# A change to a kernel

A Trainium2 kernel in raw Bass. Each change is traced through the code before it is run; then its result is given, and at the end why.

## The inputs

From the reference program:

~~~python
kernel_name = 'mk_gnn_preln_d4_gnn_r32_3507f9'
~~~

The reference program's inputs, by name, type and shape:

~~~text
x: float32 [3125, 256]
src: int32 [50000]
dst: int32 [50000]
edge_weight: float32 [50000]
edge_weight_n2: float32 [50000]
L0_gnn_W1: float32 [256, 512]
L0_gnn_b1: float32 [512]
L0_gnn_g1: float32 [512]
L0_gnn_bt1: float32 [512]
L0_gnn_W2: float32 [512, 256]
L0_gnn_b2: float32 [256]
L0_gnn_g2: float32 [256]
L0_gnn_bt2: float32 [256]
L0_gnn_eps_gin: float32 []
L1_gnn_gamma: float32 [256]
L1_gnn_beta: float32 [256]
L1_gnn_W_in: float32 [256, 256]
L1_gnn_b_in: float32 [256]
L1_gnn_W_out: float32 [256, 256]
L1_gnn_b_out: float32 [256]
L1_gnn_W_x2i: float32 [512, 512]
L1_gnn_b_x2i: float32 [512]
L1_gnn_W_h2h: float32 [256, 512]
L2_gnn_eps: float32 [1]
L2_gnn_W1: float32 [256, 256]
L2_gnn_b1: float32 [256]
L2_gnn_g1: float32 [256]
L2_gnn_be1: float32 [256]
L2_gnn_W2: float32 [256, 256]
L2_gnn_b2: float32 [256]
L2_gnn_g2: float32 [256]
L2_gnn_be2: float32 [256]
L3_gnn_W1: float32 [512, 512]
L3_gnn_b1: float32 [512]
L3_gnn_W2: float32 [512, 256]
L3_gnn_b2: float32 [256]
~~~

## The kernel

This version passes the check below. Parts that the changes do not touch are left out, as marked.

~~~python
import concourse.bass as bass
from concourse import mybir
from contextlib import ExitStack
P = 128
N = 3125
D = 256
E = 50000
EP = 125
EC = E // EP
NB = -(-N // P)
LAST = N - (NB - 1) * P
NP = NB * P
SP_IT = 5
CH_IT = 2 * SP_IT
# ... lines 15 to 21 stand in the diff
NT = -(-N // W)
LN_EPS = 1e-5
# ... lines 24 to 26 left out
SPLIT = 5
# ... lines 28 to 32 left out
PARTS = FIELDS - 2
assert PIT * COLS == EC
# ... lines 35 to 40 stand in the diff
FOLD_AT = 8
TU = 3
GTILES = -(-UNITS // TU)
assert UNITS * UNIT == NP and 2 * UNITS < ITERS and 2 * UNIT <= 512 and TU * UNIT <= 512
def rows(t):
    return LAST if t == NB - 1 else P
def width(n):
    return min(W, N - n * W)
def cols(n):
    return slice(n * W, n * W + width(n))
def ended_by(n):
    return [t for t in range(NB) if (t * P + rows(t) - 1) // W == n]
def groups_by(n):
    return [g for g in range(NB // GROUP) if ((g + 1) * GROUP * P - 1) // (TU * UNIT) == n]
def units(n):
    return slice(n * TU, min((n + 1) * TU, UNITS))
def unit_cols(n):
# ... lines 58 to 70 stand in the diff
        def sb(name, shape, dt):
            return ctx.enter_context(nc.sbuf_tensor(name, shape, dt))
        def sem(name):
# ... lines 74 to 84 stand in the diff
        Tm = Hm[:, 0:NB * D].rearrange("p (t f) -> p t f", t=NB)
        g0 = NB * D
        rowsbuf = Hm[:, g0:g0 + CH_IT * D].rearrange("p (c f) -> p c f", c=CH_IT)
        w0 = g0 + CH_IT * D
        Win = Hm[:, w0:w0 + 512].rearrange("p (k n) -> p k n", k=2)
        Wout = Hm[:, w0 + 512:w0 + 1024].rearrange("p (k n) -> p k n", k=2)
# ... lines 91 to 97 stand in the diff
        W1c = Wm[:, 0:512].rearrange("p (k n) -> p k n", k=2)
# ... lines 99 to 114 stand in the diff
        lnr = sb("lnr", [P, NB], f32)
        lnb = sb("lnb", [P, NB], f32)
# ... lines 117 to 165 left out
        part = [acc[:, 3 * NP + k * 4 * CHUNKS:3 * NP + (k + 1) * 4 * CHUNKS].rearrange("p (c r) -> p c r", r=4)
# ... lines 167 to 169 left out
        TTu = [TTm[:, k * N:k * N + NP] for k in range(2)]
        WT = [Hm[:, q * 512:(q + 1) * 512].rearrange("p (m n) -> p m n", m=2) for q in range(2)]
# ... lines 172 to 188 stand in the diff
                        ("L1_gnn_b_in", 2), ("L1_gnn_b_out", 2), ("L1_gnn_b_x2i", 4),
                        ("L2_gnn_b1", 2), ("L2_gnn_g1", 2), ("L2_gnn_be1", 2), ("L2_gnn_b2", 2),
# ... lines 191 to 193 left out
        eps_col = {0: at, 2: at + 1}
        NVEC = len(VCOL) + 2
# ... lines 196 to 208 stand in the diff
        w_loaded = sems("w_loaded", 4)
        b1_loaded = sem("b1_loaded")
        consts = sem("consts")
        stages_begun = sem("stages_begun")
# ... lines 213 to 226 left out
        merged = sem("merged")
        rec_loaded = sem("rec_loaded")
        filled = sems("filled", 8)
        emptied = sems("emptied", 8)
# ... lines 231 to 233 left out
        normed = sem("normed")
# ... lines 235 to 240 left out
        landed = sems("landed", SP_IT)
        hot = sem("hot")
        summed = sem("summed")
        added = sem("added")
        sums_clear = sem("sums_clear")
        last_clear = sem("last_clear")
# ... lines 247 to 250 left out
        u_ready = sem("u_ready")
        deg_stored = sem("deg_stored")
        rdeg_ready = sem("rdeg_ready")
        deg_loaded = sem("deg_loaded")
        parked = sem("parked")
# ... lines 256 to 266 stand in the diff
        out_stored = sem("out_stored")
        fills = [0] * 8
        jobs = {}
        def plan(stage, count, banks=range(8)):
            banks = list(banks)
            jobs[stage] = []
            for k in range(count):
                b = banks[k % len(banks)]
                fills[b] += 1
                jobs[stage].append((b, fills[b]))
# ... lines 277 to 283 left out
        plan("down0", 2 * NT)
        plan("back0", NB)
# ... lines 286 to 291 stand in the diff
        plan("up2", 2 * NT)
        plan("down2", 2 * NT)
# ... lines 294 to 301 left out
        def wait_filled(eng, stage, k):
            b, c = jobs[stage][k]
            eng.wait_ge(filled[b], c)
            return ps[b]
        def wait_emptied(eng, stage, k):
            b, c = jobs[stage][k]
            eng.wait_ge(emptied[b], c)
        def bank(stage, k):
            return jobs[stage][k][0]
        def block_starts(eng, o, row, first, count):
            at = row * CH_IT + first
            return nc.values_load_multi_w_load_instructions(
                blk_tab[o][:, ds(at, count)], engines=[eng], min_val=0, max_val=(NB - 1) * P,
                skip_runtime_bounds_check_because="a count of blocks times their nodes")[1]
        def iterations(eng, n, body, first=0):
            with eng.Fori(n * ITERS + first, (n + 1) * ITERS - 1) as i:
                body(i, False)
            body((n + 1) * ITERS - 1, True)
        def ahead(i, j, d, last):
            if j + d < SP_IT:
                return i, j + d
# ... lines 323 to 329 stand in the diff
            def edge_view(name):
                return a[name].rearrange("(p c) -> p c", p=EP)
# ... lines 332 to 335 left out
            nfull = NB - 1
# ... lines 337 to 355 left out
            def store_table(layer):
# ... lines 357 to 362 left out
                sp.dma_start(table[nfull * P:N, :], Tm[0:LAST, nfull, :]).then_inc(tab_written, 16)
            store_table(0)
            for k in range(SPLIT):
                sp.wait_ge(sc_done[k], 16 * (EC // SPLIT))
                sp.dma_start(recs[1][:, :, :] if k == 0 else part[k - 1],
                             recs_dram[k].rearrange("(p c) r -> p c r", p=P)).then_inc(rec_loaded, 16)
# ... lines 369 to 384 stand in the diff
            weight(W1c, "L2_gnn_W1", w_loaded[2])
            weight(W2c, "L2_gnn_W2", w_loaded[2])
            weight(W2e, "L3_gnn_W2", w_loaded[3])
            store_table(2)
# ... lines 389 to 410 stand in the diff
                for t in range(gidx * GROUP, (gidx + 1) * GROUP):
                    wait_emptied(sp, "back3", t)
                t0, t1 = gidx * GROUP, (gidx + 1) * GROUP
                full = min(t1, nfull)
                sp.dma_start(out[t0 * P:full * P, :].rearrange("(t p) f -> p t f", p=P),
                             xt[:, t0:full, :]).then_inc(out_stored, 16)
            sp.dma_start(out[nfull * P:N, :], xt[0:LAST, nfull, :]).then_inc(out_stored, 16)
            sp.wait_ge(out_stored, 16 * (NB // GROUP + 1))
        @block.gpsimd
        def _(pool):
# ... lines 421 to 428 left out
            nc.gpsimd.memset(zero16, 0.0).then_inc(consts, 1)
            nc.gpsimd.iota(iota_hi, [[1, CHUNKS]], base=0, channel_multiplier=0,
                           allow_small_or_imprecise_dtypes=True).then_inc(consts, 1)
            nc.gpsimd.iota(iota_lo, [[1, P]], base=0, channel_multiplier=0,
                           allow_small_or_imprecise_dtypes=True).then_inc(consts, 1)
            pool.wait_ge(consts, 9)
            nc.gpsimd.affine_select(out=ident[:, :], in_=ident[:, :], compare_op=ALU.not_equal, fill=1.0, base=0,
# ... lines 436 to 442 stand in the diff
                    pool.wait_ge(sc_staged[q], i + 1)
                    pool.sem_inc(stages_begun, 1)
                    for k in range(SC):
                        s = q * SC + k
                        if not isinstance(i, int) or s >= SPLIT:
                            pool.wait_ge(sc_done[k % SPLIT], 16 * (2 * q + k // SPLIT) + i * (32 * SC // SPLIT))
                            pool.sem_inc(stages_begun, 1)
# ... lines 450 to 453 left out
            def gather_pair(i, j, src, dst):
                pool.wait_ge(staged, i * SP_IT + j + 1)
                pool.sem_inc(stages_begun, 1)
                for c in (2 * j, 2 * j + 1):
                    pool.indirect_dma_start(
                        out=dst[:, c, :], out_offset=None, in_=src,
                        in_offset=bass.IndirectOffsetOnAxis(ap=stg_idx[:, c:c + 1], axis=0)
                    ).then_inc(landed[j], 16)
            def gathers(n, src, dst, first=0):
                with pool.Fori(n * ITERS + first, (n + 1) * ITERS) as i:
                    for j in range(SP_IT):
                        gather_pair(i, j, src, dst)
# ... lines 466 to 469 left out
            def all_filled(st):
                b, c = jobs[st][-1]
                pool.wait_ge(filled[b], c)
# ... lines 473 to 495 left out
            table_ready(2)
# ... lines 497 to 512 stand in the diff
                uses = 2 * SC // SPLIT
# ... lines 514 to 518 left out
                nc.scalar.copy(sst_rec[:, q * SC:(q + 1) * SC, :], erec[:, ds(c0, SC), :]).then_inc(sc_staged[q], 1)
# ... lines 520 to 557 left out
            def stage_pair(i, n, j):
                act.wait_ge(summed, i * CH_IT + 2 * j + 2)
                c0 = (i - n * ITERS) * CH_IT + 2 * j
                o = PASSES[n][0]
                nc.scalar.copy(stg_lw[:, 2 * j:2 * j + 2, :], recs[o][:, ds(c0, 2), 1:4])
                nc.scalar.copy(stg_idx[:, 2 * j:2 * j + 2], recs[o][:, ds(c0, 2), 0]).then_inc(staged, 1)
# ... lines 564 to 571 left out
            def take_products(st, bias, dst, nf):
                for n in range(NT):
                    for f in range(nf):
                        src = wait_filled(act, st, n * nf + f)
                        nc.scalar.activation(dst[:, f, cols(n)], src[:, 0:width(n)], ACT.Identity, bias=v(bias, f),
                                             scale=1.0).then_inc(emptied[bank(st, n * nf + f)], 1)
            def bn_deviation(k, nf):
                act.wait_ge(bn_var, k)
                nc.scalar.activation(bA[:, 0:nf], bmv[:, 0:nf, 1], ACT.Sqrt, bias=epst[:, 0:1],
                                     scale=1.0).then_inc(bn_std, 1)
                act.wait_ge(bn_ready, k)
            def scale_tiles(dst, nf, func):
                for n in range(NT):
# ... lines 585 to 591 stand in the diff
            stage_half(0, 1)
# ... lines 593 to 596 left out
            act.wait_ge(zero_filled, 16 * SPLIT)
# ... lines 598 to 636 left out
            last.then_inc(emptied[bank("turn1", 2)], 1)
            for q in range(2):
                with act.Fori(ITERS + FOLD_AT + 1 + q, ITERS + FOLD_AT + 2 + q) as i:
                    stage_iteration(i, 1)
                for k in range(2):
                    src = wait_filled(act, "fold1", 3 * q + k)
                    nc.scalar.activation(fold[q][:, k, :], src[:, :], ACT.Copy,
# ... lines 644 to 651 stand in the diff
                src = ps[5 + half][:, 0:2 * UNIT].rearrange("p (f n) -> p f n", f=2)
# ... lines 653 to 656 left out
                nc.scalar.copy(dst, src).then_inc(gates_kept, 1)
# ... lines 658 to 687 left out
            def take_q(t):
                src = wait_filled(act, "q3", t)
                if t >= QS:
                    act.wait_ge(q_stored[t % QS], 16 * (t // QS))
                nc.scalar.copy(qst[0:rows(t), t % QS, :], src[0:rows(t), :]).then_inc(emptied[bank("q3", t)], 1)
            for g in range(len(TG) + 1):
                if g < len(TG):
                    take_transpose(3, g)
# ... lines 696 to 735 stand in the diff
            def link(ins):
                nstep[0] += 1
                ins.then_inc(vstep, 1)
                dve.wait_ge(vstep, nstep[0])
# ... lines 740 to 838 left out
            def add_back(st, t):
                r = rows(t)
                src = wait_filled(dve, st, t)
                V.tensor_tensor(xt[0:r, t, :], xt[0:r, t, :], src[0:r, 0:D], ALU.add).then_inc(
                    emptied[bank(st, t)], 1)
# ... lines 844 to 851 left out
            def make_hot(i, j, wcol):
                dve.wait_ge(staged, i * SP_IT + j + 1)
                for c in (2 * j, 2 * j + 1):
                    if wcol is None:
                        last = V.tensor_scalar(oh[:, c, :], iota1[:, :], stg_lw[:, c, 0:1], None, ALU.is_equal)
                    else:
                        last = V.tensor_scalar(oh[:, c, :], iota1[:, :], stg_lw[:, c, 0:1], stg_lw[:, c, wcol:wcol + 1],
                                               ALU.is_equal, ALU.mult)
                last.then_inc(hot, 1)
            def add_chunk(i, c, dst, block0, slots):
                dve.wait_ge(summed, i * CH_IT + c + 1 + CH_IT)
                dve.wait_ge(added, i * CH_IT + c + SB)
                at = dst[:, 0:slots, ds(block0, P)]
                src = sum_bank(c)[:, 0:slots * P].rearrange("p (k n) -> p k n", k=slots)
                V.tensor_tensor(at, at, src, ALU.add).then_inc(added, 1)
# ... lines 867 to 922 left out
            def take_order():
# ... lines 924 to 929 left out
                V.tensor_tensor(recs[0][:, :, 2], recs[0][:, :, 2], p[4], ALU.add).then_inc(rec0_ready, 1)
            dve.sem_inc(added, SB)
            dve.sem_inc(joined, 2)
# ... lines 933 to 938 stand in the diff
            sort(1)
# ... lines 940 to 954 left out
            dve.wait_ge(sums_clear, 1)
            for k in range(SPLIT):
# ... lines 957 to 966 stand in the diff
                for f in range(2):
                    k = n * 2 + f
                    src = wait_filled(dve, "down0", k)
                    V.scalar_tensor_tensor(U[:, f, cols(n)], src[:, 0:width(n)], v("L0_gnn_b2", f), TT[:, f, cols(n)],
                                           ALU.add, ALU.add).then_inc(emptied[bank("down0", k)], 1)
                if n >= 1:
                    stats_of_tile("down0", U, 2, n - 1)
            link(stats_of_tile("down0", U, 2, NT - 1))
# ... lines 975 to 980 stand in the diff
                    last = V.bn_stats(bst[:, f, n, :], TT[:, f, cols(n)])
# ... lines 982 to 1016 left out
            V.tensor_tensor(W1e[:, 0:2, :], W1e[:, 0:2, :], W1e[:, 2:4, :], ALU.subtract).then_inc(wdiff, 1)
            stats_of("up2", H, 2)
            bn_scale(4, 2, "L2_gnn_g1", "L2_gnn_be1")
            stats_of("down2", U, 2)
# ... lines 1021 to 1034 stand in the diff
                    src = wait_filled(dve, "p3", t)
                    if t >= PFS:
                        dve.wait_ge(p_ready, t - PFS + 1)
# ... lines 1038 to 1090 stand in the diff
            def take_bank(st, k):
                b, c = jobs[st][k]
                if c > 1:
                    pe.wait_ge(emptied[b], c - 1)
                return ps[b]
            def done(ins, st, k):
                ins.then_inc(filled[bank(st, k)], 1)
# ... lines 1098 to 1150 left out
            def sum_pass(n, first=0, end=ITERS):
                with pe.Fori(n * ITERS + first, n * ITERS + end) as i:
                    for j in range(SP_IT):
                        sum_pair(i, j)
# ... lines 1155 to 1167 left out
            def down(st, w, nk, a0):
                for n in range(NT):
# ... lines 1170 to 1176 stand in the diff
            chunk_table(1, 0)
            counts(0, 2)
# ... lines 1179 to 1221 left out
            for q in range(2):
# ... lines 1223 to 1225 left out
                for k in range(3):
                    dst = take_bank("fold1", 3 * q + k)
                    for m in range(2):
                        if k < 2:
                            last = mm(dst[:, :], WT[q][:, m, k * P:(k + 1) * P], Wx2i[:, 2 * q + m, :],
                                      start=(m == 0), stop=(m == 1))
                        else:
# ... lines 1233 to 1243 stand in the diff
                    if j == 0:
# ... lines 1245 to 1298 left out
            for t in range(NB):
                rows_product("p3", t, 0)
# ... lines 1301 to 1349 stand in the diff
                back("back3", u_ready, lambda n: GTILES + 2 * (n + 1), ended_by(n - 1))
# ... lines 1351 to 1374 left out
~~~

## The check

Each version is built for the chip and then run in the instruction-level simulator with its race detector on. The run must end, and the outputs must be finite and agree with the reference within bounds. A version can fail by a data race, a semaphore race, a deadlock, NaN or inf, wrong values, a read of memory that it has not written, or a refusal by the build. The simulator fills memory that was never written with NaN and refuses most reads of bytes that still belong to an earlier tile. The race detector takes semaphore waits and drains, with what follows from them, as order. Queue order serves between TensorE's matmuls and transposes, except in the row-tile case below; on another engine it does not order a compute instruction's write after an earlier compute instruction's read, whatever the distance. It also counts as data races, when nothing orders them, two engines on one PSUM bank and 32-partition quadrant, reads included; two matmuls from different row tiles of one tiling mode into one bank and quadrant; and two Pool instructions in which different Q7 cores both read or both write the same 16 partitions, the cores being counted from each operand's start partition. A wait on an engine's compute instruction covers its earlier compute instructions. Most reads of SBUF or PSUM bytes last written under another tensor's name are refused, padding included.

## Change 1, to the kernel above

~~~diff
--- before.py
+++ after.py
@@ -15,7 +15,7 @@
 ITERS = -(-(E + NB * (P - 1)) // (P * CH_IT))
 CHUNKS = ITERS * CH_IT
 SB = 5
-assert CH_IT % SB == 0 and EP * EC == E
+assert CH_IT % SB == 0 and EP * EC == E and CHUNKS % (2 * CH_IT) == 0 and CHUNKS % 4 == 0
 LEAD = 2
 HID = 512
 W = 448
@@ -35,6 +35,10 @@
 MID = N // 2
 Q_FIRST = 16
 PFS = 3
+MKS = 2
+BODY = 2 * CH_IT
+PAIRS = CHUNKS // 2
+Q4 = 4
 GROUP = 5
 UNIT = 160
 UNITS = NP // UNIT
@@ -58,13 +62,14 @@
     return slice(n * TU * UNIT, min((n + 1) * TU * UNIT, NP))
 def gnn_kernel(nc, a, out):
     f32, bf16, f16, i32 = mybir.dt.float32, mybir.dt.bfloat16, mybir.dt.float16, mybir.dt.int32
+    f32r = mybir.dt.float32r
     ALU, ACT, AX = mybir.AluOpType, mybir.ActivationFunctionType, mybir.AxisListType
     ds = bass.ds
     table = nc.dram_tensor("table", [N, D], f32).ap()
     qtable = nc.dram_tensor("qtable", [N, HID], f32).ap()
     xpark = nc.dram_tensor("xpark", [N, D], f32).ap()
     degrow = nc.dram_tensor("degrow", [1, N], f32).ap()
-    rdegrow = nc.dram_tensor("rdegrow", [1, N], f32).ap()
+    loc_dram = nc.dram_tensor("loc_dram", [CHUNKS, P], bf16).ap()
     recs_dram = [nc.dram_tensor(f"recs_{k}", [P * CHUNKS, 4], f32).ap() for k in range(SPLIT)]
     ctx = ExitStack()
     with ctx:
@@ -74,11 +79,17 @@
             return ctx.enter_context(nc.semaphore(name))
         def sems(name, n):
             return [sem(f"{name}{k}") for k in range(n)]
-        x = sb("x", [P, NB * D], f32)
+        with ExitStack() as early:
+            acc = early.enter_context(nc.sbuf_tensor("acc", [P, 2 * 3 * NP], f32))
+            x = early.enter_context(nc.sbuf_tensor("x", [P, NB * D], f32))
+            rec1 = early.enter_context(nc.sbuf_tensor("rec1", [P, CHUNKS, 4], f32))
+        PT = sb("PT", [P, NB, 2, HID], f32r)
+        ohT = sb("ohT", [P, CH_IT, P], f32r)
+        rec1_rest = sb("rec1_rest", [P, 4 * CHUNKS - CH_IT * P], f32)
+        PTf = PT[:, :, :, :].rearrange("p b r f -> p (b r f)")
         xt = x[:, :].rearrange("p (t f) -> p t f", t=NB)
         TTm = sb("TT", [P, N + NP], f32)
         TT = TTm[:, 0:2 * N].rearrange("p (k n) -> p k n", k=2)
-        acc = sb("acc", [P, 2 * 3 * NP], f32)
         sums = [acc[:, o * 3 * NP:(o + 1) * 3 * NP].rearrange("p (k n) -> p k n", k=3) for o in range(2)]
         Hm = sb("H", [P, 4 * NP + 260], f32)
         H = Hm[:, 0:4 * NP].rearrange("p (k n) -> p k n", k=4)
@@ -91,7 +102,7 @@
         Wx2i = Hm[:, w0 + 1024:w0 + 3072].rearrange("p (k n) -> p k n", k=4)
         Wh2h = Hm[:, w0 + 3072:w0 + 4096].rearrange("p (k n) -> p k n", k=2)
         W1e = Hm[:, w0:w0 + 2048].rearrange("p (k n) -> p k n", k=4)
-        recs = [sb(f"rec{o}", [P, CHUNKS, 4], f32) for o in range(2)]
+        recs = [sb("rec0", [P, CHUNKS, 4], f32), rec1]
         Wm = sb("Wm", [P, 2048], f32)
         W1a = Wm[:, 0:1024].rearrange("p (k n) -> p k n", k=2)
         W2a = Wm[:, 1024:2048].rearrange("p (k n) -> p k n", k=4)
@@ -99,16 +110,22 @@
         W2c = Wm[:, 512:1024].rearrange("p (k n) -> p k n", k=2)
         W2e = Wm[:, 1024:2048].rearrange("p (k n) -> p k n", k=4)
         b1bc = Wm[:, 0:HID]
+        b2bc = Wm[:, HID:HID + D]
         oh = sb("oh", [P, CH_IT, P], f32)
         iota1 = sb("iota1", [P, P], f32)
         ident = sb("ident", [P, P], f32)
         identb = sb("identb", [P, P], bf16)
         ones = sb("ones", [P, P], f32)
         stg_idx = sb("stg_idx", [P, CH_IT], i32)
+        stg_row = sb("stg_row", [P, BODY], i32)
+        stg_loc = sb("stg_loc", [P, BODY], f32)
+        node_col = sb("node_col", [P, 1], f32)
         stg_lw = sb("stg_lw", [P, CH_IT, 3], f32)
         blk_tabs = sb("blk_tabs", [64, CHUNKS], i32)
         blk_tab = [blk_tabs[32 * o:32 * o + 1, :] for o in range(2)]
-        rdeg_sq = sb("rdeg_sq", [EP, N // EP], f32)
+        deg_col = sb("deg_col", [P, NB], f32)
+        rdeg_col = sb("rdeg_col", [P, NB], f32)
+        full_col = sb("full_col", [P, NB], f32)
         vec = sb("vec", [P, 48], f32)
         lnst = sb("lnst", [P, 2 * GROUP, 6], f32)
         lnmv = sb("lnmv", [P, NB, 2], f32)
@@ -172,17 +189,16 @@
         fold = [Wm[:, q * 1024:(q + 1) * 1024].rearrange("p (k n) -> p k n", k=2) for q in range(2)]
         fold_row = [w[0:1, :, :].rearrange("p k n -> p (k n)") for w in (Win, Wout)]
         U = sums[0]
-        PT = acc[:, 0:NB * 3 * HID // 2].bitcast(bf16).rearrange("p (b r f) -> p b r f", b=NB, r=3)
-        PTf = acc[:, 0:NB * 3 * HID // 2].bitcast(bf16)
-        hbuf = x[:, 0:CH_IT * HID].rearrange("p (c f) -> p c f", c=CH_IT)
-        pf = [recs[1][:, :, :].rearrange("p c r -> p (c r)")[:, q * HID:(q + 1) * HID] for q in range(PFS)]
+        hbuf = TTm[:, 0:CH_IT * HID].rearrange("p (c f) -> p c f", c=CH_IT)
+        row_of = CH_IT * P // 2
+        loc_row = [m[:, at:at + row_of].bitcast(bf16) for m, at in ((TTm, CH_IT * HID), (Wm, 0))]
+        assert CH_IT * HID + row_of <= N + NP
+        pf = [rec1[:, :, :].rearrange("p c r -> p (c r)")[:, q * HID:(q + 1) * HID] for q in range(PFS)]
+        top = [oh[:, :, :].rearrange("p c n -> p (c n)")[:, q * HID:(q + 1) * HID] for q in range(MKS)]
         qst = rowsbuf.rearrange("p c f -> p (c f)").rearrange("p (q f) -> p q f", f=HID)
         QS = 5
-        ohb = oh[:, :, :].rearrange("p c n -> p (c n)").bitcast(bf16).rearrange("p (c n h) -> p c n h", n=P, h=2)
-        ohT = recs[1][:, :, :].rearrange("p c r -> p (c r)")[:, 0:CH_IT * P // 2].bitcast(bf16).rearrange(
-            "p (c n) -> p c n", n=P)
-        deg = TT[:, 0, :]
-        rdeg = TT[:, 1, :]
+        LQ = CHUNKS // Q4
+        locs = Hm[0:LQ, 0:CHUNKS * P // LQ // 2].bitcast(bf16).rearrange("p (q n) -> p q n", q=Q4)
         VCOL, at = {}, 0
         for name, n in (("L0_gnn_b1", 4), ("L0_gnn_g1", 4), ("L0_gnn_bt1", 4), ("L0_gnn_b2", 2),
                         ("L0_gnn_g2", 2), ("L0_gnn_bt2", 2), ("L1_gnn_gamma", 2), ("L1_gnn_beta", 2),
@@ -196,13 +212,15 @@
         def v(name, k=None):
             o, n = VCOL[name]
             return vec[:, o:o + n] if k is None else vec[:, o + k:o + k + 1]
-        ps = [ctx.enter_context(nc.psum_tensor(f"ps{b}", [P, 512], f32)) for b in range(8)]
-        flip_bank = ps[SB + 2][:, 0:P].bitcast(bf16).rearrange("p (c n) -> p c n", n=P)
-        def spread_bank(c):
-            return ps[SB + c % 2][:, :]
+        psum = ctx.enter_context(nc.psum_tensor("psum", [P, 8 * 512], f32))
+        ps = [psum[:, b * 512:(b + 1) * 512] for b in range(8)]
+        def spread_banks(g):
+            return psum[:, (4 + 2 * (g % 2)) * 512:(6 + 2 * (g % 2)) * 512].rearrange("p (c f) -> p c f", c=2)
+        def hidden_bank(c):
+            return ps[c % 4]
         def sum_bank(c):
             return ps[c % SB][:, :]
-        CONSTS = 12
+        CONSTS = 13
         edges_loaded = sem("edges_loaded")
         x_loaded = sem("x_loaded")
         vec_loaded = sem("vec_loaded")
@@ -256,11 +274,19 @@
         unparked = sem("unparked")
         q_stored = sems("q_stored", QS)
         wdiff = sem("wdiff")
-        p_sum = sem("p_sum")
+        p_made = sem("p_made")
+        p_top = sem("p_top")
         p_hi = sem("p_hi")
         p_ready = sem("p_ready")
-        flipped = sem("flipped")
-        flip_copied = sem("flip_copied")
+        x_full = sem("x_full")
+        locs_ready = sem("locs_ready")
+        locs_stored = sem("locs_stored")
+        row_loaded = sems("row_loaded", 2)
+        staged4 = sem("staged4")
+        turned = sem("turned")
+        rose = sem("rose")
+        near = sem("near")
+        hot4 = sem("hot4")
         spread = sem("spread")
         joined = sem("joined")
         relued = sem("relued")
@@ -286,6 +312,7 @@
         plan("T1", 2 * len(TG))
         plan("turn1", 3, (5, 6, 7))
         plan("fold1", 6, (5, 6, 7))
+        plan("locs1", 1, (5,))
         plan("gates1", 4 * GTILES, range(4))
         plan("back1", NB, range(4, 8))
         plan("T2", 2 * len(TG))
@@ -323,7 +350,7 @@
             return None if last else (i + 1, j + d - SP_IT)
         PASSES = [(0, None, 0), (0, 1, 0), (1, 2, 1), (1, 1, 0), (0, None, 0)]
         ORDER = ["count1", "table1", "count0", "table0", "T0", "up0", "down0", "back0", "T1", "turn1", "fold1",
-                 "gates1", "back1", "T2", "up2", "down2", "back2", "T3", "q3", "p3", "down3", "back3"]
+                 "locs1", "gates1", "back1", "T2", "up2", "down2", "back2", "T3", "q3", "p3", "down3", "back3"]
         block = ctx.enter_context(nc.Block())
         @block.sync
         def _(sp):
@@ -369,16 +396,20 @@
             sp.wait_ge(added, CHUNKS + SB)
             sp.dma_start(degrow, sums[0][0:1, 2, 0:N]).then_inc(deg_stored, 16)
             sp.wait_ge(deg_stored, 16)
-            sp.dma_start(rdeg_sq[:, :], degrow.rearrange("o (p c) -> (o p) c", p=EP)).then_inc(deg_loaded, 16)
+            with nc.allow_non_contiguous_dma(reason="a degree for each partition"):
+                sp.dma_start(deg_col[:, 0:nfull], degrow[:, 0:nfull * P].rearrange("o (t p) -> p (o t)", p=P)).then_inc(
+                    deg_loaded, 16)
+                sp.dma_start(deg_col[0:LAST, nfull:NB], degrow[:, nfull * P:N].rearrange("o n -> n o")).then_inc(
+                    deg_loaded, 16)
             b, c = jobs["down0"][-1]
             sp.wait_ge(filled[b], c)
             weight(Win, "L1_gnn_W_in", w_loaded[1])
             weight(Wout, "L1_gnn_W_out", w_loaded[1])
             weight(Wx2i, "L1_gnn_W_x2i", w_loaded[1])
             weight(Wh2h, "L1_gnn_W_h2h", w_loaded[1])
-            sp.wait_ge(rdeg_ready, 2)
-            sp.dma_start(rdegrow.rearrange("o (p c) -> (o p) c", p=EP), rdeg_sq[:, :]).then_inc(deg_stored, 16)
             store_table(1)
+            sp.wait_ge(locs_ready, 1)
+            sp.dma_start(loc_dram.rearrange("(q p) n -> p q n", q=Q4), locs).then_inc(locs_stored, 16)
             for k in range(1, 5):
                 b, c = jobs["gates1"][-k]
                 sp.wait_ge(filled[b], c)
@@ -389,22 +420,30 @@
             weight(W1e, "L3_gnn_W1", w_loaded[3])
             b, c = jobs["down2"][-1]
             sp.wait_ge(filled[b], c)
-            sp.dma_start(b1bc, a["L3_gnn_b1"].rearrange("(o n) -> o n", o=1).to_broadcast([P, HID])).then_inc(
-                b1_loaded, 16)
-            sp.wait_ge(normed, 4 * NB)
+            for dst, name, n in ((b1bc, "L3_gnn_b1", HID), (b2bc, "L3_gnn_b2", D)):
+                sp.dma_start(dst, a[name].rearrange("(o n) -> o n", o=1).to_broadcast([P, n])).then_inc(b1_loaded, 16)
+            for t in range(NB):
+                wait_emptied(sp, "q3", t)
+                sp.dma_start(qtable[t * P:t * P + rows(t), :], qst[0:rows(t), t % QS, :]).then_inc(q_stored[t % QS], 16)
+            sp.wait_ge(x_full, NB)
             main, tail = tiles(xpark)
             sp.dma_start(main, xt[:, 0:nfull, :]).then_inc(parked, 16)
             sp.dma_start(tail, xt[0:LAST, nfull, :]).then_inc(parked, 16)
-            for t in range(NB):
-                wait_emptied(sp, "q3", t)
-                sp.dma_start(qtable[t * P:t * P + rows(t), :], qst[0:rows(t), t % QS, :]).then_inc(q_stored[t % QS], 16)
             b, c = jobs["p3"][-1]
             sp.wait_ge(filled[b], c)
-            sp.wait_ge(deg_stored, 32)
-            sp.dma_start(deg, degrow.to_broadcast([P, N])).then_inc(deg_loaded, 16)
-            sp.dma_start(rdeg, rdegrow.to_broadcast([P, N])).then_inc(deg_loaded, 16)
+            sp.wait_ge(locs_stored, 16)
+            def load_row(i, q):
+                sp.dma_start(loc_row[q], loc_dram[ds(i * CH_IT, CH_IT), :].rearrange("c n -> (c n)").rearrange(
+                    "(o n) -> o n", o=1).to_broadcast([P, CH_IT * P])).then_inc(row_loaded[q], 16)
+            load_row(0, 0)
+            sp.wait_ge(p_ready, NB)
+            load_row(1, 1)
+            with sp.Fori(1, ITERS // 2) as i:
+                for q in range(2):
+                    sp.wait_ge(rose, i * CH_IT + q * SP_IT - SP_IT)
+                    load_row(i * 2 + q, q)
             sp.wait_ge(parked, 32)
-            sp.wait_ge(summed, 5 * CHUNKS + CH_IT)
+            sp.wait_ge(spread, PAIRS)
             sp.dma_start(xt[:, 0:nfull, :], main).then_inc(unparked, 16)
             sp.dma_start(xt[0:LAST, nfull, :], tail).then_inc(unparked, 16)
             for gidx in range(NB // GROUP):
@@ -436,7 +475,9 @@
                                     pattern=[[-1, P]], channel_multiplier=1).then_inc(consts, 1)
             nc.gpsimd.affine_select(out=tri, in_=tri, compare_op=ALU.is_gt, fill=0.0, base=0,
                                     pattern=[[1, EP]], channel_multiplier=-1).then_inc(consts, 1)
-            pool.wait_ge(consts, CONSTS - 1)
+            pool.wait_ge(consts, CONSTS - 2)
+            nc.gpsimd.iota(node_col[:, :], [[0, 1]], base=-1, channel_multiplier=-1,
+                           allow_small_or_imprecise_dtypes=True).then_inc(consts, 1)
             nc.gpsimd.tensor_copy(identb[:, :], ident[:, :]).then_inc(consts, 1)
             def scatter_stage(i):
                 for q in range(2):
@@ -497,16 +538,22 @@
             gathers(3, table, rowsbuf)
             all_filled("T3")
             nc.gpsimd.memset(Hm[:, 0:NB * D], 0.0).then_inc(sums_clear, 1)
-            pool.wait_ge(parked, 32)
+            all_filled("p3")
+            nc.gpsimd.memset(Hm[:, NB * D:4 * NP], 0.0).then_inc(sums_clear, 1)
             for q in range(QS):
                 pool.wait_ge(q_stored[q], 16 * (NB // QS))
-            for j in range(4):
-                gather_pair(4 * ITERS, j, qtable, hbuf)
-            all_filled("p3")
-            nc.gpsimd.memset(Hm[:, NB * D:4 * NP], 0.0).then_inc(sums_clear, 1)
-            for j in range(4, SP_IT):
-                gather_pair(4 * ITERS, j, qtable, hbuf)
-            gathers(4, qtable, hbuf, 1)
+            def gather_hidden(i, q):
+                pool.wait_ge(staged4, i + 1)
+                for j in range(SP_IT):
+                    pool.wait_ge(summed, i * CH_IT + (4 * CHUNKS + 2 * j + 2))
+                    for c in (2 * j, 2 * j + 1):
+                        pool.indirect_dma_start(
+                            out=hbuf[:, c, :], out_offset=None, in_=qtable,
+                            in_offset=bass.IndirectOffsetOnAxis(ap=stg_row[:, q * CH_IT + c:q * CH_IT + c + 1], axis=0)
+                        ).then_inc(landed[j], 16)
+            with pool.Fori(0, ITERS // 2) as i:
+                for q in range(2):
+                    gather_hidden(i * 2 + q, q)
         @block.scalar
         def _(act):
             def stage_half(i, q):
@@ -585,7 +632,6 @@
                     for f in range(nf):
                         nc.scalar.activation(dst[:, f, cols(n)], dst[:, f, cols(n)], func, bias=bC[:, f:f + 1],
                                              scale=bA[:, f:f + 1]).then_inc(act_ready, 1)
-            act.sem_inc(flip_copied, 1)
             act.sem_inc(gates_kept, 1)
             act.wait_ge(order_ready, 1)
             stage_half(0, 0)
@@ -644,8 +690,13 @@
                                          scale=bA[:, k:k + 1]).then_inc(emptied[bank("fold1", 3 * q + k)], 1)
                 src = wait_filled(act, "fold1", 3 * q + 2)
                 nc.scalar.copy(fold_row[q], src[0:1, :]).then_inc(emptied[bank("fold1", 3 * q + 2)], 1)
+            src = wait_filled(act, "locs1", 0)
+            nc.scalar.copy(locs.rearrange("p q n -> p (q n)"), src[0:LQ, :]).then_inc(emptied[bank("locs1", 0)], 1)
+            act.wait_ge(emptied[bank("locs1", 0)], jobs["locs1"][0][1])
+            act.sem_inc(locs_ready, 1)
             with act.Fori(ITERS + FOLD_AT + 3, 2 * ITERS) as i:
                 stage_iteration(i, 1)
+            act.wait_ge(locs_stored, 16)
             act.wait_ge(merged, SPLIT - 1)
             def keep_gates(u, half):
                 act.wait_ge(gates_begun, 2 * u + half + 1)
@@ -696,40 +747,71 @@
                 for t in blocks_of(g - 1):
                     if t < Q_FIRST:
                         take_q(t)
-            for j in range(4):
-                stage_pair(4 * ITERS, 4, j)
-            def p_part(t, part3):
-                nc.scalar.copy(PT[0:rows(t), t, part3, :], pf[t % PFS][0:rows(t), :]).then_inc(p_hi, 1)
-            for t in range(NB + 1):
-                if t < NB:
-                    wait_emptied(act, "p3", t)
-                    if t == NB - 1:
-                        act.wait_ge(last_clear, 1)
-                    p_part(t, 0)
-                if t >= 1:
-                    act.wait_ge(p_sum, t)
-                    p_part(t - 1, 1)
+            def stage_rows(i, q):
+                sl = slice(q * CH_IT, (q + 1) * CH_IT)
+                nc.scalar.activation(stg_loc[:, sl], recs[0][:, ds(i * CH_IT, CH_IT), 1], ACT.Copy, scale=-1.0)
+                nc.scalar.copy(stg_row[:, sl], recs[0][:, ds(i * CH_IT, CH_IT), 0]).then_inc(staged4, 1)
+            stage_rows(0, 0)
+            stage_rows(1, 1)
+            def p_part(t):
+                act.wait_ge(p_top, t + 1)
+                nc.scalar.copy(PT[0:rows(t), t, 0, :], top[t % MKS][0:rows(t), :]).then_inc(p_hi, 1)
+            act.wait_ge(last_clear, 1)
+            for t in range(NB):
+                p_part(t)
                 if Q_FIRST + t < NB:
                     take_q(Q_FIRST + t)
-            def flips(i, j):
-                l = i - 4 * ITERS
-                act.wait_ge(flipped, l * SP_IT + j + 1)
-                act.wait_ge(spread, l * CH_IT + 2 * j + 2)
-                nc.scalar.copy(ohT[:, 2 * j:2 * j + 2, :], flip_bank).then_inc(flip_copied, 1)
-            def relus(i, j):
+            def turn(I, g):
+                q, j = g // SP_IT, g % SP_IT
+                act.wait_ge(row_loaded[q], I * 16 + 16)
+                act.wait_ge(spread, I * CH_IT + g + 1)
+                t = ohT[:, 2 * j:2 * j + 2, :].rearrange("p c n -> p (c n)")
+                nc.scalar.activation(t, loc_row[q][:, 2 * j * P:(2 * j + 2) * P], ACT.Abs, bias=node_col[:, 0:1],
+                                     scale=1.0).then_inc(rose, 1)
+                act.wait_ge(rose, I * CH_IT + g + 1)
+                nc.scalar.activation(t, t.bitcast(f32), ACT.Relu, bias=ones[:, 0:1], scale=-1.0).then_inc(turned, 1)
+            def hot(I, g):
+                j = g % SP_IT
+                act.wait_ge(summed, I * BODY + (4 * CHUNKS + 2 * g + 2))
                 for c in (2 * j, 2 * j + 1):
-                    act.wait_ge(joined, (i - 4 * ITERS) * CH_IT + c + 3)
-                    nc.scalar.activation(hbuf[:, c, :], hbuf[:, c, :], ACT.Relu).then_inc(relued, 1)
+                    col = g // SP_IT * CH_IT + c
+                    last = nc.scalar.activation(oh[:, c, :], iota1[:, :], ACT.Abs, bias=stg_loc[:, col:col + 1], scale=1.0)
+                last.then_inc(near, 1)
+                act.wait_ge(near, I * CH_IT + g + 1)
+                t = oh[:, 2 * j:2 * j + 2, :]
+                nc.scalar.activation(t, t, ACT.Relu, bias=ones[:, 0:1], scale=-1.0).then_inc(hot4, 1)
+            def relu(I, g):
+                j = g % SP_IT
+                act.wait_ge(joined, I * CH_IT + g + 3)
+                t = hbuf[:, 2 * j:2 * j + 2, :]
+                nc.scalar.activation(t, t, ACT.Relu).then_inc(relued, 1)
             act.wait_ge(p_ready, NB)
-            flips(4 * ITERS, 0)
-            flips(4 * ITERS, 1)
-            relus(4 * ITERS, 0)
-            def body4(i, last):
-                for j in range(SP_IT):
-                    for d, do in ((4, lambda i, j: stage_pair(i, 4, j)), (2, flips), (1, relus)):
-                        if (nxt := ahead(i, j, d, last)) is not None:
-                            do(*nxt)
-            iterations(act, 4, body4)
+            for g in range(3):
+                turn(0, g)
+            hot(0, 0)
+            hot(0, 1)
+            relu(0, 0)
+            def body4(I, last):
+                for g in range(CH_IT):
+                    for d, do in ((1, relu), (3, turn), (2, hot)):
+                        if g + d < CH_IT:
+                            do(I, g + d)
+                        elif not last:
+                            do(I + 1, g + d - CH_IT)
+                    if not last and g == SP_IT:
+                        stage_rows(I * 2 + 2, 0)
+                if not last:
+                    stage_rows(I * 2 + 3, 1)
+            with act.Fori(0, ITERS // 2 - 1) as I:
+                body4(I, False)
+            body4(ITERS // 2 - 1, True)
+            for n in range(NT):
+                for f in range(2):
+                    src = wait_filled(act, "down3", 2 * n + f)
+                    b, c = jobs["down3"][2 * n + f]
+                    nc.scalar.copy(U[:, f, cols(n)], src[:, 0:width(n)]).then_inc(emptied[b], 1)
+                    act.wait_ge(emptied[b], c)
+                    act.sem_inc(u_ready, 1)
         @block.vector
         def _(dve):
             nstep = [0]
@@ -933,6 +1015,7 @@
             dve.sem_inc(made, 1)
             V.memset(epst[:, :], LN_EPS)
             V.memset(TTm[:, 2 * N:N + NP], 0.0)
+            V.memset(deg_col[:, :], 1.0)
             link(V.memset(lnmv[:, :, :], 1.0))
             dve.wait_ge(edges_loaded, 64)
             dve.wait_ge(consts, CONSTS)
@@ -957,10 +1040,6 @@
                 dve.wait_ge(sc_done[k], 16 * (EC // SPLIT))
             sum_pass(0)
             gin_input(eps_col[0])
-            dve.wait_ge(deg_loaded, 16)
-            V.tensor_scalar(rdeg_sq[:, :], rdeg_sq[:, :], 1e-8, None, ALU.add).then_inc(rdeg_ready, 1)
-            dve.wait_ge(rdeg_ready, 1)
-            V.reciprocal(rdeg_sq[:, :], rdeg_sq[:, :]).then_inc(rdeg_ready, 1)
             stats_of("up0", H, 4)
             bn_scale(1, 4, "L0_gnn_g1", "L0_gnn_bt1")
             for n in range(NT):
@@ -975,6 +1054,10 @@
             bn_scale(2, 2, "L0_gnn_g2", "L0_gnn_bt2")
             layer_norm(1, "back0")
             take_transposes(1)
+            dve.wait_ge(deg_loaded, 32)
+            link(V.tensor_scalar(rdeg_col[:, :], deg_col[:, :], 1e-8, None, ALU.add))
+            link(V.reciprocal(rdeg_col[:, :], rdeg_col[:, :]))
+            V.tensor_tensor(full_col[:, :], deg_col[:, :], rdeg_col[:, :], ALU.mult).then_inc(rdeg_ready, 1)
             dve.wait_ge(sums_clear, 3)
             def node_stats(f):
                 for n in range(NT):
@@ -1021,14 +1104,15 @@
             bn_scale(5, 2, "L2_gnn_g2", "L2_gnn_be2")
             layer_norm(3, "back2")
             take_transposes(3)
-            V.memset(PT[:, NB - 1, :, :].rearrange("p r f -> p (r f)"), 0.0).then_inc(last_clear, 1)
-            dve.wait_ge(b1_loaded, 16)
-            def hots(i, j):
-                make_hot(i, j, None)
-            hots(4 * ITERS, 0)
-            hots(4 * ITERS, 1)
-            def p_written(t, part3):
-                return max(1, 2 * t) if part3 == 0 else min(2 * t + 3, 2 * NB)
+            V.memset(PT[:, NB - 1, :, :].rearrange("p r f -> p (r f)").bitcast(f32), 0.0).then_inc(last_clear, 1)
+            dve.wait_ge(b1_loaded, 32)
+            dve.wait_ge(rdeg_ready, 1)
+            dve.wait_ge(normed, 4 * NB)
+            for t in range(NB):
+                r = rows(t)
+                V.scalar_tensor_tensor(xt[0:r, t, :], b2bc[0:r, :], full_col[0:r, t:t + 1], xt[0:r, t, :], ALU.mult,
+                                       ALU.add).then_inc(x_full, 1)
+            dve.wait_ge(merged, SPLIT - 1)
             for t in range(NB + 2):
                 if t < NB:
                     r = rows(t)
@@ -1038,53 +1122,58 @@
                     V.tensor_tensor(pf[t % PFS][0:r, :], src[0:r, :], b1bc[0:r, :],
                                     ALU.add).then_inc(emptied[bank("p3", t)], 1)
                 if 1 <= t <= NB:
-                    r, p = rows(t - 1), pf[(t - 1) % PFS]
-                    dve.wait_ge(p_hi, p_written(t - 1, 0))
-                    V.tensor_tensor(p[0:r, :], p[0:r, :], PT[0:r, t - 1, 0, :], ALU.subtract).then_inc(p_sum, 1)
+                    u = t - 1
+                    r = rows(u)
+                    wait_emptied(dve, "p3", u)
+                    if u >= MKS:
+                        dve.wait_ge(p_hi, u - MKS + 1)
+                        dve.wait_ge(p_ready, u - MKS + 1)
+                    V.tensor_scalar(top[u % MKS][0:r, :].bitcast(i32), pf[u % PFS][0:r, :].bitcast(i32), -4096, None,
+                                    ALU.bitwise_and).then_inc(p_top, 1)
                 if t >= 2:
-                    r, p = rows(t - 2), pf[(t - 2) % PFS]
-                    dve.wait_ge(p_hi, p_written(t - 2, 1))
-                    V.tensor_tensor(PT[0:r, t - 2, 2, :], p[0:r, :], PT[0:r, t - 2, 1, :],
+                    u = t - 2
+                    r = rows(u)
+                    dve.wait_ge(p_top, u + 1)
+                    if u * 2 * HID + 2 * HID > 2 * 3 * NP:
+                        dve.wait_ge(parked, 32)
+                    V.tensor_tensor(PT[0:r, u, 1, :], pf[u % PFS][0:r, :], top[u % MKS][0:r, :],
                                     ALU.subtract).then_inc(p_ready, 1)
-            dve.wait_ge(last_clear, 1)
             dve.wait_ge(sums_clear, 6)
-            def join(i, j):
-                dve.wait_ge(landed[j], 32 * i + 32)
-                for c in (2 * j, 2 * j + 1):
-                    dve.wait_ge(spread, (i - 4 * ITERS) * CH_IT + c + 1 + CH_IT)
-                    V.tensor_tensor(hbuf[:, c, :], hbuf[:, c, :], spread_bank(c), ALU.add).then_inc(joined, 1)
-            def add_hidden(i, j, start):
-                for c in (2 * j, 2 * j + 1):
-                    add_chunk(i, c, H, start[c], 4)
-            join(4 * ITERS, 0)
-            def body4(i, last):
-                first = block_starts(mybir.EngineType.DVE, 0, i - 4 * ITERS, 0, CH_IT)
-                for j in range(SP_IT):
-                    if (nxt := ahead(i, j, 2, last)) is not None:
-                        hots(*nxt)
-                    if j >= 1:
-                        add_hidden(i, j - 1, first)
-                    if (nxt := ahead(i, j, 1, last)) is not None:
-                        join(*nxt)
-                add_hidden(i, SP_IT - 1, first)
-            iterations(dve, 4, body4)
+            def join(I, g):
+                j = g % SP_IT
+                dve.wait_ge(landed[j], I * 64 + (32 * 4 * ITERS + 32 * (g // SP_IT) + 32))
+                dve.wait_ge(spread, I * CH_IT + g + 3)
+                t = hbuf[:, 2 * j:2 * j + 2, :]
+                V.tensor_tensor(t, t, spread_banks(g), ALU.add).then_inc(joined, 1)
+            def add_hidden(I, g, blocks):
+                for c in (2 * g, 2 * g + 1):
+                    dve.wait_ge(summed, I * BODY + (4 * CHUNKS + CH_IT + c + 1))
+                    dve.wait_ge(added, I * BODY + (4 * CHUNKS + c + SB))
+                    at = H[:, :, ds(blocks[c], P)]
+                    V.tensor_tensor(at, at, hidden_bank(c).rearrange("p (k n) -> p k n", k=4), ALU.add).then_inc(added, 1)
+            join(0, 0)
+            def body4(I, last):
+                blocks = block_starts(mybir.EngineType.DVE, 0, I * 2, 0, BODY)
+                for g in range(CH_IT):
+                    if g >= 1:
+                        add_hidden(I, g - 1, blocks)
+                    if g + 1 < CH_IT:
+                        join(I, g + 1)
+                    elif not last:
+                        join(I + 1, 0)
+                add_hidden(I, CH_IT - 1, blocks)
+            with dve.Fori(0, ITERS // 2 - 1) as I:
+                body4(I, False)
+            body4(ITERS // 2 - 1, True)
             dve.wait_ge(added, 5 * CHUNKS + SB)
-            dve.wait_ge(deg_loaded, 48)
-            for n in range(NT):
-                for f in range(2):
-                    k = n * 2 + f
-                    src = wait_filled(dve, "down3", k)
-                    b, c = jobs["down3"][k]
-                    V.scalar_tensor_tensor(U[:, f, cols(n)], deg[:, cols(n)], v("L3_gnn_b2", f), src[:, 0:width(n)],
-                                           ALU.mult, ALU.add).then_inc(emptied[b], 1)
-                    dve.wait_ge(emptied[b], c)
-                    V.tensor_tensor(U[:, f, cols(n)], U[:, f, cols(n)], rdeg[:, cols(n)], ALU.mult).then_inc(u_ready, 1)
-                if n == 1:
-                    dve.wait_ge(unparked, 32)
-                for t in ended_by(n - 1):
-                    add_back("back3", t)
-            for t in ended_by(NT - 1):
-                add_back("back3", t)
+            def finish_rows(t):
+                r = rows(t)
+                src = wait_filled(dve, "back3", t)
+                V.scalar_tensor_tensor(xt[0:r, t, :], src[0:r, 0:D], rdeg_col[0:r, t:t + 1], xt[0:r, t, :], ALU.mult,
+                                       ALU.add).then_inc(emptied[bank("back3", t)], 1)
+            dve.wait_ge(unparked, 32)
+            for t in range(NB):
+                finish_rows(t)
         @block.tensor
         def _(pe):
             mm = nc.tensor.matmul
@@ -1170,7 +1259,7 @@
                     pe.wait_ge(act_ready, a0 + nk * (n + 1))
                     products(st, n, 2, [(w[:, k, :], H[:, k, cols(n)]) for k in range(nk)], n * 2)
             pe.sem_inc(summed, CH_IT)
-            pe.sem_inc(spread, CH_IT)
+            pe.sem_inc(spread, 2)
             pe.sem_inc(used, RING)
             pe.wait_ge(consts, CONSTS)
             counts(1, 1)
@@ -1233,11 +1322,19 @@
                             last = mm(dst[0:1, :], ccol[:, 2 * q + m:2 * q + m + 1], Wx2i[:, 2 * q + m, :],
                                       start=(m == 0), stop=(m == 1))
                     done(last, "fold1", 3 * q + k)
-            sum_pass(1, FOLD_AT + 2, ITERS)
+            sum_pass(1, FOLD_AT + 2, FOLD_AT + 3)
+            for k in range(3):
+                wait_emptied(pe, "fold1", 3 + k)
+            dst = take_bank("locs1", 0)
+            for q in range(Q4):
+                last = nc.tensor.transpose(dst[0:LQ, q * P:(q + 1) * P], recs[0][:, q * LQ:(q + 1) * LQ, 1], ident[:, :])
+            done(last, "locs1", 0)
+            sum_pass(1, FOLD_AT + 3, ITERS)
             pass_end(1)
             pe.wait_ge(act_ready, 8 * NT)
             for k in range(6):
                 wait_emptied(pe, "fold1", k)
+            wait_emptied(pe, "locs1", 0)
             with pe.Fori(0, UNITS) as u:
                 for half, j in ((h, j) for h in range(2) for j in range(SP_IT)):
                     sum_pair(u * 2 + (2 * ITERS + half), j)
@@ -1301,49 +1398,41 @@
                 if Q_FIRST + t < NB:
                     rows_product("q3", Q_FIRST + t, 2)
             drained("down3")
-            def flip(i, j):
-                l = i - 4 * ITERS
-                pe.wait_ge(hot, i * SP_IT + j + 1)
-                pe.wait_ge(flip_copied, l * SP_IT + j + 1)
-                for c in range(2):
-                    last = nc.tensor.transpose(flip_bank[:, c, :], ohb[:, 2 * j + c, :, 1], identb[:, :])
-                last.then_inc(flipped, 1)
-            def spread_pair(i, j, starts):
-                l = i - 4 * ITERS
-                pe.wait_ge(flip_copied, l * SP_IT + j + 2)
-                for c in (2 * j, 2 * j + 1):
-                    pe.wait_ge(joined, l * CH_IT + c + 1)
-                    for part3 in range(3):
-                        last = mm(spread_bank(c), ohT[:, c, :],
-                                  PTf[:, ds(starts[c % 2] * (3 * HID // P) + part3 * HID, HID)], start=(part3 == 0),
-                                  stop=(part3 == 2))
-                    last.then_inc(spread, 1)
-            def sum_hidden(i, j):
-                l = i - 4 * ITERS
-                pe.wait_ge(relued, l * CH_IT + 2 * j + 2)
-                for c in (2 * j, 2 * j + 1):
-                    pe.wait_ge(added, i * CH_IT + c + 1)
+            def spread_pair(I, g, blocks):
+                j = g % SP_IT
+                pe.wait_ge(turned, I * CH_IT + g + 1)
+                pe.wait_ge(joined, I * CH_IT + g + 1)
+                dst = spread_banks(g)
+                for k in range(2):
+                    for part in range(2):
+                        last = mm(dst[:, k, :], ohT[:, 2 * j + k, :], PTf[:, ds(blocks[k] * (2 * HID // P) + part * HID, HID)],
+                                  start=(part == 0), stop=(part == 1))
+                last.then_inc(spread, 1)
+            def sum_hidden(I, g):
+                j = g % SP_IT
+                pe.wait_ge(hot4, I * CH_IT + g + 1)
+                pe.wait_ge(relued, I * CH_IT + g + 1)
+                for c in (2 * g, 2 * g + 1):
+                    pe.wait_ge(added, I * BODY + (4 * CHUNKS + SB - 4 + c + 1))
                     for k in range(4):
-                        last = mm(sum_bank(c)[:, k * P:(k + 1) * P], hbuf[:, c, k * P:(k + 1) * P], oh[:, c, :],
-                                  start=True, stop=True)
+                        last = mm(hidden_bank(c)[:, k * P:(k + 1) * P], hbuf[:, c % CH_IT, k * P:(k + 1) * P],
+                                  oh[:, c % CH_IT, :], start=True, stop=True)
                     last.then_inc(summed, 1)
             PEE = mybir.EngineType.PE
-            flip(4 * ITERS, 0)
             pe.wait_ge(p_ready, NB)
-            flip(4 * ITERS, 1)
-            spread_pair(4 * ITERS, 0, block_starts(PEE, 0, 0, 0, 2))
-            def body4(i, last):
-                l = i - 4 * ITERS
-                first = block_starts(PEE, 0, l, 2, CH_IT - 2)
-                if not last:
-                    first = (*first, *block_starts(PEE, 0, l + 1, 0, 2))
-                for j in range(SP_IT):
-                    if (nxt := ahead(i, j, 1, last)) is not None:
-                        spread_pair(*nxt, first[2 * j:2 * j + 2])
-                    if (nxt := ahead(i, j, 2, last)) is not None:
-                        flip(*nxt)
-                    sum_hidden(i, j)
-            iterations(pe, 4, body4)
+            pe.wait_ge(p_hi, NB)
+            spread_pair(0, 0, block_starts(PEE, 0, 0, 0, 2))
+            def body4(I, last):
+                blocks = block_starts(PEE, 0, I * 2, 2, BODY - 2 if last else BODY)
+                for g in range(CH_IT):
+                    if g + 1 < CH_IT:
+                        spread_pair(I, g + 1, blocks[2 * g:2 * g + 2])
+                    elif not last:
+                        spread_pair(I + 1, 0, blocks[2 * g:2 * g + 2])
+                    sum_hidden(I, g)
+            with pe.Fori(0, ITERS // 2 - 1) as I:
+                body4(I, False)
+            body4(ITERS // 2 - 1, True)
             pe.wait_ge(added, 5 * CHUNKS + SB)
             for n in range(NT):
                 products("down3", n, 2, [(W2e[:, k, :], H[:, k, cols(n)]) for k in range(4)], n * 2)
~~~

### Trace

1. Hunks in order.
- Constants: the assert, `MKS`, `BODY` = 20, `PAIRS`, `Q4`. With NB = 25, `ITERS` = 42, `CHUNKS` = 420, so `PAIRS` = 210 and `LQ` = 105.
- DRAM: `rdegrow` goes, `loc_dram` comes.
- SBUF: `acc`, `x`, `rec1` are allocated and released; `PT`, `ohT`, `rec1_rest` take their place.
- Small tiles: `stg_row`, `stg_loc`, `node_col`, degree columns.
- Views: `hbuf` moves to `TTm`; `loc_row`, `top`, `locs` are new.
- PSUM: one tensor `psum`; banks 4-7 spread, 0-3 hidden.
- Semaphores and plan: new counts, `locs1` on bank 5.
- SP: degree loads, `loc_dram` store, q stores before parking, row loads, new unpark wait.
- Pool: `node_col`, memset order, `gather_hidden`.
- ScalarE: `locs` copy, `turn`, `hot`, `relu`, copies into `U`.
- VectorE: p3 split, `join`, `add_hidden`, `finish_rows`.
- TensorE: `locs1` transposes, fp32r spread, `sum_hidden`.

2. Do the overlaid tensors line up? `acc` is 2*3*3200*4 = 76800 bytes and `x` is 25600, sum 102400. `PT` is 25*2*512*4 = 102400. `rec1` is 6720; `ohT` 5120 plus `rec1_rest` 1600 is 6720. Released in one stack and re-taken in order, `PT` covers `acc` and then `x`, and `ohT` covers the head of `rec1`. One block of `PT` is 4096 bytes, so `x` begins inside block 18 (76800/4096 = 18.75). Small tiles grow by about 364 bytes net; the whole total cannot be formed because some allocations are left out.

3. Are the partial rows of `PT` written under its own name? The memset of `PT[:, NB - 1]` covers all partitions of block 24, and `last_clear` is awaited by ScalarE. Other blocks have 128 rows. VectorE waits `parked` when u*1024 + 1024 > 19200, so from u = 18, the block that first enters `x`. The memset of block 24 itself is issued before any `parked` wait. It writes floats 24576 to 25599, which are `x` tiles 21 (floats 24576-24831) to 24, while `x_full` later reads and writes `xt[:, 21..24]`. This is followed in the next step.

4. Memset of block 24 against `xt`. `PT` spans 25600 floats, `acc` 19200 of them, so block 24 is `x` floats 5376 to 6399, tiles 21 to 24. At the memset, `xt` holds the rows that the later loop `V.scalar_tensor_tensor(xt[0:r, t, :], ..., xt[0:r, t, :], ...)` reads as residual. That loop comes after the memset in VectorE's program, and between them stand only waits on `b1_loaded`, `rdeg_ready`, `normed`. So for t = 21 the loop would read bytes last written as `PT`, and the residual of the last four tiles would be zeroed. This depends on the actual placement of `PT` over `x`, which the sizes in step 2 give if allocation is in order. If an allocator puts the tensors exactly in the released order, the read is refused as another tensor's bytes. Does another line save it? `take_transposes(3)` comes before the memset, but it only copies transposes from PSUM into `TT`. The park DMA waits `x_full`, which needs this loop, so it cannot have saved `xt` earlier.

5. Could the accumulated order differ? `acc` is taken first, `x` second, `rec1` third, and the sizes match term by term. The VectorE guard `if u * 2 * HID + 2 * HID > 2 * 3 * NP: dve.wait_ge(parked, 32)` compares against `acc`'s length exactly, so the code itself takes `PT` beyond 19200 floats as lying on `x`. For u = 24 it demands `parked`; the memset of the same block has no such wait.

6. Does Pool's second memset respect `qst`? `qst` is `rowsbuf`, `Hm[:, 6400:8960]`. The new order is `all_filled("p3")`, then `memset(Hm[:, NB * D:4 * NP], 0.0)` over floats 6400-12799, and only then `wait_ge(q_stored[q], 80)`. ScalarE's `take_q(24)` waits `q_stored[4]` at 64, which covers the stores up to 19. Stores 20-24 are not awaited by a `q_stored` wait before the memset. `parked` counts later DMAs on the same queue, and `all_filled("p3")` carries VectorE's `parked` wait of u = 18 through `emptied` of `p3` 21. So for those stores the memset leans on `parked`, not on `q_stored`.

7. Unpark. `spread` starts at 2 by `pe.sem_inc(spread, 2)` and gains one per pair, ending at 212. SP's `wait_ge(spread, PAIRS)` is 210, met after pair 207. Pairs 208 and 209 may still read `PT` when `xt` is rewritten. If their blocks are 19 or higher, this is another race.

8. Loop counts. `spread_pair(g)` waits `joined` 10I+g+1, and with 2 seeded that is the join of g-2, the same bank pair: closes. `join` waits `spread` g+3, the pair itself: closes. `turn` waits `spread` g+1, so pair g-2 is done, and its slot was last used by g-5. `hot` waits `summed` 2g+2 over a seed of 10, meaning pair g-5. `load_row` waits `rose` 10i+5q-5, the last reader of that row. `sum_hidden` on bank c%4 waits `added` at SB-4+c+1, which is chunk c-4. All close.

9. Encoding. Padding location 0 gives |0-1-p| >= 1, and `Relu(1-x)` gives 0. Locations up to 128 are exact in bf16. `loc_row[1]` lies on `b1bc` and part of `b2bc`, and its first load waits `p_ready` 25, after both were read. This holds.

10. Ranking. Step 4 comes first in VectorE's program: the memset destroys `xt` tiles 21-24, and the `x_full` loop reads them under the name `x`. Its reading depends on no timing but on the placement, and on whether the residual is still in `x`. The printed loop `xt + b2bc*full_col` and `finish_rows` say it is. Step 7's are unordered accesses that a detector reports whatever the timing. The refusal of a read of bytes last written under `PT` is met before `p3` fills for the last time, so it precedes that race. Forecast: the run stops on the read of `xt` tile 21, with a data race the next most likely report.

Verdict before the run: it reads memory that it has not written, or goes out of bounds (chance of passing: 4 in 100).

### Result

The version failed with a data race.

~~~text
RaceCondition: Single-core race (core 0)
READ(x) without proper synchronization with prior op WRITE(PT) which is DVE instruction #5765, but this READ is only synchronized with DVE instructions through #5764.
Prior Instruction I-6178 : DVE Memset wait:S[emptied7]>=35 out=[dt.float32@PT_set+24576:[[25600, 128], [1, 1024]]] mode=Const constant=0  update:S[last_clear]++1
Current Instruction I-6203 : DVE TensorScalarPtr out=[dt.float32@x_set+5376:[[6400, 128], [1, 256]]] in=[dt.float32@Wm_set+512:[[2048, 128], [1, 256]], dt.float32@full_col_set+21:[[25, 128], [1, 1]], dt.float32@x_set+5376:[[6400, 128], [1, 256]]] op0=AluOpType.mult reverse0=False op1=AluOpType.add reverse1=False apply_transpose=False is_tensor_scalar_addr=False is_scalar_tensor_tensor=True is_tensor_tensor_scan=False negate_second_output=False  update:S[x_full]++1
~~~

## Trying a fix

Step 4 found it: I-6178, the memset of PT+24576, lies on x+5376, which I-6203 reads for tile 21. The memset must follow parked. ScalarE's part 0 from block 19 lacks that wait too; step 7 names one more early access, mended as well, and step 6's memset goes behind the `q_stored` waits.

~~~diff
--- before.py
+++ after.py
@@ -444,5 +444,5 @@
                     load_row(i * 2 + q, q)
             sp.wait_ge(parked, 32)
-            sp.wait_ge(spread, PAIRS)
+            sp.wait_ge(spread, PAIRS + 2)
             sp.dma_start(xt[:, 0:nfull, :], main).then_inc(unparked, 16)
             sp.dma_start(xt[0:LAST, nfull, :], tail).then_inc(unparked, 16)
@@ -540,7 +540,7 @@
             nc.gpsimd.memset(Hm[:, 0:NB * D], 0.0).then_inc(sums_clear, 1)
             all_filled("p3")
-            nc.gpsimd.memset(Hm[:, NB * D:4 * NP], 0.0).then_inc(sums_clear, 1)
             for q in range(QS):
                 pool.wait_ge(q_stored[q], 16 * (NB // QS))
+            nc.gpsimd.memset(Hm[:, NB * D:4 * NP], 0.0).then_inc(sums_clear, 1)
             def gather_hidden(i, q):
                 pool.wait_ge(staged4, i + 1)
@@ -756,6 +756,9 @@
             def p_part(t):
                 act.wait_ge(p_top, t + 1)
+                if t * 2 * HID + HID > 2 * 3 * NP:
+                    act.wait_ge(parked, 32)
+                if t == NB - 1:
+                    act.wait_ge(last_clear, 1)
                 nc.scalar.copy(PT[0:rows(t), t, 0, :], top[t % MKS][0:rows(t), :]).then_inc(p_hi, 1)
-            act.wait_ge(last_clear, 1)
             for t in range(NB):
                 p_part(t)
@@ -1105,5 +1108,4 @@
             layer_norm(3, "back2")
             take_transposes(3)
-            V.memset(PT[:, NB - 1, :, :].rearrange("p r f -> p (r f)").bitcast(f32), 0.0).then_inc(last_clear, 1)
             dve.wait_ge(b1_loaded, 32)
             dve.wait_ge(rdeg_ready, 1)
@@ -1122,4 +1124,7 @@
                     V.tensor_tensor(pf[t % PFS][0:r, :], src[0:r, :], b1bc[0:r, :],
                                     ALU.add).then_inc(emptied[bank("p3", t)], 1)
+                if t == NB - 1:
+                    dve.wait_ge(parked, 32)
+                    V.memset(PT[:, NB - 1, :, :].rearrange("p r f -> p (r f)").bitcast(f32), 0.0).then_inc(last_clear, 1)
                 if 1 <= t <= NB:
                     u = t - 1
~~~

The memset now follows the parking reads and precedes p_top 25, which both writers of block 24 await. ScalarE reaches its parked wait only at block 19, after take_q(24), so SP can finish parking and no cycle forms. Pool clears qst after its stores, and SP restores x after all 212 counts. The larger risk is a second fault in the untested spread loop, its fp32r products or the bit mask. Chance of passing: 62 in 100.

The patched version passed the check.

The pass confirms the set of edits together, not the two sidelines from steps 6 and 7 or ScalarE's wait alone; the patched version was not run on a chip. The patch cures the fault. It gives up the early clear and the overlap of ScalarE's copy of block 19 with parking. The text before the run says "from block 19", but only block 19 was open: from block 20 on, `p_part` waits for a `p_top` that VectorE raises after its own `parked` wait for block 18. VectorE's wait at `t == NB - 1` repeats one already passed for block 18.

## Why change 1 failed

Deciding rule, from the check and the message: VectorE queue order is not synchronization, and in the failing version only ScalarE waits for `last_clear` in the printed lines. A wait alone would not cure it, since the rows would already be zero. Before the change `PT` lay in `acc` alone, so its clear could not reach `x`.

A chip would be harmed too (not run). The Trainium skill's VectorE page reports that one intervening DVE op removed the stale read, and here 21 tile updates intervene before tile 21. The zeros would very likely be read and the residual of tiles 21 to 24 lost.

The trace in hindsight. Steps 4 and 10 found the right pair but the wrong report. Step 10 says "Its reading depends on no timing" and counts only step 7 as "unordered accesses", assuming without a check that VectorE's queue ordered the memset before the read. Step 4 had itself listed the waits between them, none on `last_clear`.

Step 3 followed only VectorE's `parked` wait. ScalarE's `p_part(19)` waits `p_top` 20, issued before VectorE's first `parked` wait, yet block 19 starts at float 19456, inside `x`. The patched version adds that wait.

Step 7's count holds, and the patched version waits for `PAIRS + 2`. Its "19 or higher" leaves out block 18, whose last 256 floats lie in `x`, as step 2 had noted. Step 6 has the order of the lines right: Pool's second memset came before its waits on `q_stored`, and the patched version puts it after them. The message names neither of these two pairs, so the runs did not show them as faults.

To carry over. When a tensor is laid over one that is still live, check every early clear and every writing engine, not just one, for a wait that follows the old data's last use. On VectorE, look for a semaphore wait or a drain that orders such a write before a later read, directly or through what follows from it, before counting them as ordered.
